# A change to a kernel

A Trainium2 kernel in Tile for eight cores. Each change is traced through the code before it is run; then its result is given, and at the end why.

## The kernel

This version passes the check below. Parts that the changes do not touch are left out, as marked.

~~~python
import concourse.bass as bass
from concourse import mybir
from concourse.masks import make_identity
F32 = mybir.dt.float32
BF = mybir.dt.bfloat16
I32 = mybir.dt.int32
U32 = mybir.dt.uint32
I16 = mybir.dt.int16
AF = mybir.ActivationFunctionType
ALU = mybir.AluOpType
AX = mybir.AxisListType.X
MAGIC = 12582912.0
GROUPS = [list(range(8))]
def input_shard_spec():
    b8 = ("core_a", "core_b", "hbm")
    return {"x": (b8, None, None), "ctx_768": (b8, None, None)}
PE = mybir.EngineType.PE
ACT = mybir.EngineType.Activation
DVE = mybir.EngineType.DVE
POOL = mybir.EngineType.Pool
def head_of(g, hh, m):
    return 8 * g + (m // 2) * 4 + hh * 2 + m % 2
# ... lines 23 to 28 stand in the diff
    def ps(self, shape, dt=F32, name="f"):
        return self.pp.tile(shape, dt, tag="f", name=name, bufs=2)
    def load(self):
        nc, cp, wp, ins = self.nc, self.cp, self.wp, self.ins
        self.ident = cp.tile([128, 128], BF, name="ident")
        make_identity(nc, self.ident[:])
        self.mhalf = cp.tile([128, 1], F32, name="mhalf")
        nc.gpsimd.memset(self.mhalf[:], -0.5)
        self.wz = cp.tile([128, 512], BF, name="wz")
        nc.vector.memset(self.wz[:], 0.0)
        z = cp.tile([128, 1], F32, name="zero1")
        nc.vector.memset(z[:], 0.0)
        z2 = wp.tile([128, 1], F32, name="zero2")
        nc.scalar.activation(z2[:], z[:], AF.Exp)
        self.c = [cp.tile([128, 4, 192], BF, name=f"c_sb{h}") for h in range(2)]
        self.c2 = [cp.tile([128, 4, 2, 64], BF, name=f"c2_{h}") for h in range(2)]
        self.x = [cp.tile([128, 2, 256], BF, name=f"x_sb{b}") for b in range(2)]
        xv = ins["x"][0].rearrange("(l t m) d -> m l t d", t=4, m=4)
        cv = ins["ctx_768"][0].rearrange("(p j) d -> p j d", j=8)
        wkv = ins["L0_xattn_w_kv"]
        wqv = ins["L0_xattn_w_q"].rearrange("(k p) f -> p k f", p=128)
        self.wq = [cp.tile([128, 2, 512], BF, name=f"wq{h}", tag=f"wq{h}") for h in range(2)]
        self.wkv0 = [[cp.tile([128, 512], BF, name=f"w{m}0{h}", tag=f"w{m}0{h}") for h in range(2)] for m in range(2)]
        self.wkv1 = [[cp.tile([128, 512], BF, name=f"w{m}1{h}", tag=f"w{m}1{h}") for h in range(2)] for m in range(2)]
        def ldkv(eng, m, h):
            cs = slice(m * 1024 + h * 512, m * 1024 + h * 512 + 512)
# ... lines 55 to 72 stand in the diff
            return t
        self.bout0 = bcast("bout0", "L0_xattn_b_out")
        self.wout = cp.tile([128, 8, 256], BF, name="wout", tag="wout")
        nc.sync.dma_start(out=self.wout[:], in_=ins["L0_xattn_w_out"].rearrange("(k p) f -> p k f", p=128))
        self.wr = cp.tile([128, 2, 8], BF, name="wr")
        nc.sync.dma_start(out=self.wr[:], in_=ins["L0_ffn_Wr"].rearrange("(k p) f -> p k f", p=128))
        self.br = cp.tile([1, 8], BF, name="br")
        nc.sync.dma_start(out=self.br[:], in_=ins["L0_ffn_br"][:].unsqueeze(0))
        self.w1nat = {}
        for nm in ("q", "v", "o"):
            n = 256 if nm in "qo" else 192
            t = cp.tile([128, 2, n], BF, name=f"l1{nm}w")
            nc.sync.dma_start(out=t[:], in_=ins[f"L1_xattn_{nm}_w"].rearrange("(k p) f -> p k f", p=128))
            self.w1nat[nm] = t
# ... lines 87 to 90 left out
        for t, key in ((self.qbp, "L1_xattn_q_b"), (self.vbp, "L1_xattn_v_b")):
            for b in range(2):
                for a in range(2):
                    src = ins[key][:].rearrange("(g a b c) -> a b c g", g=2, a=2, b=2)[a, b]
                    nc.sync.dma_start(out=t[b * 64 + a * 32:b * 64 + a * 32 + 32, :], in_=src, allow_slow_non_contiguous=True)
        self.win = cp.tile([128, 2, 1024], BF, name="win", tag="win")
        nc.sync.dma_start(out=self.win[:], in_=ins["L1_ffn_W_in"].rearrange("(k p) f -> p k f", p=128))
        self.wo2 = cp.tile([128, 8, 256], BF, name="wo2")
        nc.sync.dma_start(out=self.wo2[:], in_=ins["L1_ffn_W_out"].rearrange("(k p) f -> p k f", p=128))
        self.bin = cp.tile([128, 8], BF, name="bin")
        nc.sync.dma_start(out=self.bin[:], in_=ins["L1_ffn_b_in"][:].rearrange("(t p) -> p t", p=128), allow_slow_non_contiguous=True)
        self.bo2 = bcast("bo2", "L1_ffn_b_out")
    def constants(self):
        nc, cp, wp = self.nc, self.cp, self.wp
# ... lines 105 to 107 left out
        nc.gpsimd.memset(self.onesr[:], 0.0)
        for r in (0, 64):
            nc.gpsimd.memset(self.onesr[r:r + 1, :], 1.0)
        self.ones2 = cp.tile([128, 128], BF, name="ones2")
        nc.gpsimd.memset(self.ones2[:], 0.0)
        for r in (0, 64):
            nc.gpsimd.memset(self.ones2[r:r + 2, :], 1.0)
        self.onesf = cp.tile([1, 128], F32, name="onesf")
        nc.gpsimd.memset(self.onesf[:], 1.0)
        m8 = wp.tile([128, 8], F32, name="m8")
        nc.vector.tensor_reduce(m8[:], self.ident[:].rearrange("p (s d) -> p s d", d=16), axis=AX, op=ALU.max)
        self.mask = cp.tile([128, 4], F32, name="mask")
        nc.vector.tensor_tensor(self.mask[:], m8[:, 0:4], m8[:, 4:8], op=ALU.add)
        self.b1 = cp.tile([128, 2, 256], BF, name="b1g")
# ... lines 122 to 127 stand in the diff
        nc.gpsimd.tensor_copy(self.brf[:], self.br[:])
        self.qbf = cp.tile([128, 2], F32, name="qbf")
        self.vbf = cp.tile([128, 2], F32, name="vbf")
        nc.gpsimd.tensor_copy(self.qbf[:], self.qbp[:])
        nc.gpsimd.tensor_copy(self.vbf[:], self.vbp[:])
        self.vbq = cp.tile([128, 256], BF, name="vbq")
# ... lines 134 to 143 stand in the diff
                nc.gpsimd.tensor_tensor(self.xb[b][:, i, :], self.x[b][:, i, :], self.bout0[:], op=ALU.add)
        self.wop = cp.tile([128, 2, 2, 4, 2, 16], BF, name="wop")
        for f in range(2):
            for b in range(2):
                nc.gpsimd.tensor_copy(self.wop[:, f, b].rearrange("p m t d -> p t m d"),
                                      self.w1nat["o"][:, f, b * 128:(b + 1) * 128].rearrange("p (t m d) -> p t m d", t=2, m=4))
    def alloc(self):
        cp = self.cp
        self.xT = [cp.tile([128, 2, 256], BF, name=f"xT{b}") for b in range(2)]
        self.cT0 = cp.tile([128, 1024], BF, name="cT0")
        self.cT1 = cp.tile([128, 1024], BF, name="cT1")
        self.qT = [[cp.tile([128, 256], BF, name=f"qT{h}{b}", tag=f"qT{h}{b}") for b in range(2)] for h in range(8)]
        self.kT = [cp.tile([128, 1024], BF, name=f"kT{h}", tag=f"kT{h}") for h in range(8)]
        self.va = [[cp.tile([128, 4, 4, 65], BF, name=f"va{q}{c}", tag=f"va{q}{c}") for c in range(2)] for q in range(4)]
        for q in range(4):
# ... lines 159 to 172 stand in the diff
        self.owT = cp.tile([128, 2, 256], BF, name="owT")
        self.oT = [[cp.tile([128, 128], BF, name=f"oT{b}{g}") for g in range(4)] for b in range(2)]
        self.x2n = cp.tile([128, 4, 256], F32, name="x2n")
# ... lines 176 to 182 stand in the diff
        for i, x in enumerate(xs):
            st = wp.tile([128, 6], F32, name="ln_st")
            nc.vector.bn_stats(st[:], x)
            nc.vector.bn_aggr(mv[:, i, :], st[:])
        rs = wp.tile([128, n], F32, name="ln_rs")
# ... lines 188 to 196 stand in the diff
        for i, s in enumerate(src):
            for k in range(nk):
                for h in range(2):
                    r = slice(h * 64, h * 64 + 64)
                    nc.tensor.transpose(ps[h][:, k, i, :], s[r, k * 128:(k + 1) * 128], self.ident[r, h * 64:h * 64 + 64])
# ... lines 202 to 211 stand in the diff
            for d in range(2):
                nc.vector.tensor_copy(self.c2[h][:, :, d, :], self.c[h][:, :, 128:192])
        for e, dst in ((0, self.cT0), (1, self.cT1)):
            p = self.ps([128, 1024], BF, name="ctp")
            for j in range(8):
                src = self.c[j // 4][:, j % 4, 0:128] if e == 0 else self.c2[j // 4][:, j % 4, :, :].rearrange("p a b -> p (a b)")
                nc.tensor.transpose(p[:, j * 128:(j + 1) * 128], src, self.ident[:])
            if e == 0:
                nc.vector.tensor_copy(dst[:], p[:])
            else:
                nc.scalar.copy(dst[:], p[:])
    def warm(self, n):
        nc = self.nc
        p = self.pp.tile([128, 2, 512], F32, tag="s", name="warm", bufs=2)
        for i in range(n):
            nc.tensor.matmul(p[:, i % 2, :], self.wz[:, 0:128], self.wz[:], start=True, stop=True, skip_group_check=True)
    def mm64(self, outs, items):
        nc = self.nc
        first = True
        for i, parts in enumerate(items):
            for l, r, dup in ((p[0], p[1], p[2]) for p in parts if p[2]):
                for h, (lh, rh) in enumerate((l, r)):
                    rows = slice(h * 64, h * 64 + 64)
                    nc.tensor.matmul(outs[h][i], lh[rows], rh[rows], start=first, stop=False, skip_group_check=True)
                first = False
        begun = not first
        for i, parts in enumerate(items):
            full = [p for p in parts if not p[2]]
            for h in range(2):
                for n, p in enumerate(full):
                    nc.tensor.matmul(outs[h][i], p[h][0], p[h][1], start=not begun and i == 0 and n == 0, stop=n == len(full) - 1, skip_group_check=True)
    def l0_q(self, hp, blocks):
        nc = self.nc
        w = self.wq[hp // 4]
        cs = slice((hp % 4) * 128, (hp % 4) * 128 + 128)
        if len(blocks) == 1:
            b = blocks[0]
            p = self.ps([128, 256], name="qp")
            for k in range(2):
                nc.tensor.matmul(p[:], w[:, k, cs], self.xT[b][:, k, :], start=k == 0, stop=k == 1)
            nc.vector.tensor_copy(self.qT[hp][b][:], p[:])
            return
        ps = [self.ps([128, 256], name="qp") for _ in range(2)]
# ... lines 255 to 260 stand in the diff
        w0, w1 = self.wkv0[0][hp // 4], self.wkv1[0][hp // 4]
        sl = [slice(0, 512), slice(512, 1024)]
        ps = [self.ps([128, 512], name="kp") for _ in range(2)]
        self.mm64([[p[:]] for p in ps], [[tuple((w0[:, cs], self.cT0[:, c]) for c in sl) + (False,),
                                          tuple((w1[:, cs], self.cT1[:, c]) for c in sl) + (True,)]])
        nc.vector.tensor_copy(self.kT[hp][:, sl[0]], ps[0][:])
        if act:
            nc.scalar.copy(self.kT[hp][:, sl[1]], ps[1][:])
        else:
            nc.vector.tensor_copy(self.kT[hp][:, sl[1]], ps[1][:])
    def l0_v(self, q, c):
        nc = self.nc
        cs = slice((q % 2) * 256, (q % 2) * 256 + 256)
        w0, w1 = self.wkv0[1][q // 2], self.wkv1[1][q // 2]
        js = [[slice((4 * c + 2 * h + i) * 128, (4 * c + 2 * h + i + 1) * 128) for i in range(2)] for h in range(2)]
        ps = [self.ps([128, 2, 256], name="vp") for _ in range(2)]
        self.mm64([[p[:, i, :] for i in range(2)] for p in ps],
                  [[tuple((self.cT0[:, js[h][i]], w0[:, cs]) for h in range(2)) + (False,),
                    tuple((self.cT1[:, js[h][i]], w1[:, cs]) for h in range(2)) + (True,)] for i in range(2)])
        for h in range(2):
            nc.vector.tensor_copy(self.va[q][c][:, 2 * h:2 * h + 2, :, 0:64], ps[h][:].rearrange("p j (h d) -> p j h d", h=4))
    def scores(self, unit, k):
        nc = self.nc
        layer, pr, b = unit
        s = self.pp.tile([128, 2, 2, 256], F32, tag="s", name="sc", bufs=2)
        for jj in range(2):
            js = slice((2 * k + jj) * 128, (2 * k + jj + 1) * 128)
            for hh in range(2):
                r = slice(hh * 64, hh * 64 + 64)
                if layer == 0:
                    kk, qq = self.kT[pr][r, js], self.qT[pr][b][r, :]
                else:
                    kk, qq = self.vT[pr // 4][r, js], self.q1[pr // 4][b][r, pr % 4, :]
                nc.tensor.matmul(s[:, hh, jj, :], kk, qq, start=True, stop=True, skip_group_check=True)
        return s
    def expo(self, unit, s):
        pt = self.wp.tile([128, 2, 2, 256], BF, name="pt", bufs=5)
        self.nc.scalar.activation(pt[:], s[:], AF.Exp, scale=0.125 if unit[0] == 0 else 0.25)
        return pt
    def av(self, unit, k, pt):
        nc, wp = self.nc, self.wp
        layer, pr, b = unit
        dv = 64 if layer == 0 else 16
        if k == 0:
            self.acc = self.pp.tile([128, 2, 512], F32, tag="acc", name="acc", bufs=1)
        acc = self.acc
        w = 2 * (dv + 1)
        for hh in range(2):
            for jj in range(2):
                j = 2 * k + jj
                for t in range(2):
                    for rg in range(2):
                        r = slice(rg * 64, rg * 64 + 64)
                        if layer == 0:
                            v = self.va[pr // 2][j // 4][r, j % 4, (pr % 2) * 2 + hh, :]
                        else:
                            v = self.ka[j][r, (pr // 4) * 8 + hh * 4 + pr % 4, :]
                        o = hh * w + t * (dv + 1)
                        nc.tensor.matmul(acc[:, rg, o:o + dv + 1], pt[r, hh, jj, t * 128:(t + 1) * 128], v,
                                         start=(k == 0 and hh == 0 and jj == 0 and t == 0), stop=k == 3, skip_group_check=True)
# ... lines 321 to 335 stand in the diff
            o = self.ao1[b][h0 // 4][:, h0 % 4::2, :, :].rearrange("p h t d -> p t h d")
# ... lines 337 to 360 stand in the diff
        nc, wp = self.nc, self.wp
        p = self.ps([128, 2], name="xrp")
        for k in range(2):
            nc.tensor.matmul(p[:, k:k + 1], self.xr[0:1, k * 128:(k + 1) * 128], self.onesf[0:1, 0:1], start=True, stop=True, skip_group_check=True)
        self.xrT = wp.tile([128, 2], F32, name="xrT")
        nc.vector.tensor_copy(self.xrT[:], p[:])
    def route1(self):
        nc, wp, ins = self.nc, self.wp, self.ins
        p = self.ps([1, 8], name="rt")
        for k in range(2):
            nc.tensor.matmul(p[:], self.xrT[:, k:k + 1], self.wrf[:, k, :], start=k == 0, stop=k == 1)
        sc = wp.tile([1, 8], F32, name="rsc")
        nc.vector.tensor_tensor(sc[:], p[:], self.brf[:], op=ALU.add)
        mx = wp.tile([1, 8], F32, name="rmx")
# ... lines 375 to 389 stand in the diff
        for e in range(2):
# ... lines 391 to 397 stand in the diff
    def moe2(self, b):
        nc, wp = self.nc, self.wp
# ... lines 400 to 411 stand in the diff
        for m in range(4):
# ... lines 413 to 418 stand in the diff
        nc = self.nc
        ps = [self.ps([128, 256], name="q1p") for _ in range(2)]
        gs = [slice(g * 128, (g + 1) * 128) for g in range(2)]
        self.mm64([[p[:]] for p in ps], [[tuple((self.qwT[:, k, g], self.x3T[b][:, k, :]) for g in gs) + (False,) for k in range(2)]])
        for g in range(2):
            for m in range(4):
                nc.vector.tensor_scalar(self.q1[g][b][:, m, :], ps[g][:], self.qbf[:, g:g + 1], self.mask[:, m:m + 1], op0=ALU.add, op1=ALU.mult)
    def l1_wT(self, nm):
        nc = self.nc
        w = self.w1nat[nm]
        p = self.ps([128, 2, 256], BF, name="wtp")
        es = ((0, 0), (1, 128)) if nm == "q" else ((0, 0), (1, 64))
        for e, c0 in es:
            for f in range(2):
                nc.tensor.transpose(p[:, e, f * 128:(f + 1) * 128], w[:, f, c0:c0 + 128], self.ident[:])
        for e in range(2):
            for g in range(2):
                if nm == "q":
                    d, r = self.qwT[:, e, g * 128:(g + 1) * 128], slice(0, 128)
                elif e == 0:
# ... lines 439 to 445 left out
    def l1_vT(self, g):
# ... lines 447 to 450 left out
        self.mm64([[p[:]] for p in ps], [[tuple((self.vwT0[:, cs], self.cT0[:, c]) for c in sl) + (False,),
                                          tuple((self.vwT1[:, cs], self.cT1[:, c]) for c in sl) + (True,)]])
        for h in range(2):
            nc.vector.tensor_scalar(self.vT[g][:, sl[h]], ps[h][:], self.vbf[:, g:g + 1], None, op0=ALU.add)
    def l1_ka(self, c):
# ... lines 456 to 458 left out
        self.mm64([[p[:, i, :] for i in range(2)] for p in ps],
                  [[tuple((self.cT0[:, js[h][i]], self.vwT0[:]) for h in range(2)) + (False,),
                    tuple((self.cT1[:, js[h][i]], self.vwT1[:]) for h in range(2)) + (True,)] for i in range(2)])
        for h in range(2):
            for i in range(2):
                nc.vector.tensor_tensor(self.ka[4 * c + 2 * h + i][:, :, 0:16], ps[h][:, i, :].rearrange("p (h d) -> p h d", h=16),
                                        self.vbq[:].rearrange("p (h d) -> p h d", h=16), op=ALU.add)
    def l1_owT(self):
        nc = self.nc
        p = self.ps([128, 2, 256], BF, name="wop_p")
        for f in range(2):
            for b in range(2):
                nc.tensor.transpose(p[:, b, f * 128:(f + 1) * 128], self.wop[:, f, b].rearrange("p m t d -> p (m t d)"), self.ident[:])
        nc.vector.tensor_copy(self.owT[:], p[:])
    def winT_(self, q):
        nc = self.nc
        if q == 0:
            self.winT = [self.cp.tile([128, 4, 256], BF, name=f"winT{i}", tag=f"wq{i}") for i in range(2)]
        p = self.ps([128, 4, 256], BF, name="wip")
        for i in range(4):
            for k in range(2):
# ... lines 480 to 508 stand in the diff
        self.x3, self.xn4, self.x3b = (
            [t[:, i, :] for t in [cp.tile([128, 2, 256], F32, name=f"{nm}{h}", tag=f"{tg}{h}") for h in range(2)] for i in range(2)]
            for nm, tg in (("x3", "x1"), ("xn4", "x2"), ("x3b", "xb")))
        self.am4 = cp.tile([128, 4], F32, name="am4")
    def winq_(self, k):
        nc = self.nc
        p = self.ps([128, 1024], BF, name="wqp")
        for f in range(8):
            nc.tensor.transpose(p[:, f * 128:(f + 1) * 128], self.wqi[f // 2][:, f % 2, k * 128:(k + 1) * 128], self.ident[:])
        for h in range(2):
            nc.vector.tensor_copy(self.winq[k][h][:], p[:, h * 512:(h + 1) * 512])
    def post1a(self, b, g):
        nc = self.nc
        p = self.ps([128, 128], F32, name="o1t")
        for h in range(4):
            for m in range(4):
                r = slice(m * 32, m * 32 + 32)
                nc.tensor.matmul(p[r, h * 32:h * 32 + 32], self.ao1[b][g][r, h, :, :].rearrange("p t d -> p (t d)"), self.ident[r, m * 32:m * 32 + 32],
                                 start=True, stop=True, tile_position=(m * 32, m * 32), skip_group_check=True)
        nc.vector.tensor_copy(self.oT[b][g][:], p[:])
    def post1b(self, g):
        nc, wp = self.nc, self.wp
        p = self.ps([128, 256], name="op1")
# ... lines 532 to 540 stand in the diff
        nc.vector.tensor_reduce(m[:], am, axis=AX, op=ALU.max)
        p = self.ps([1, 128], name="gm_p")
        nc.tensor.transpose(p[:], m[:], self.identf[:])
        mine = cp.tile([1, 1], F32, name=f"gm_mine{tag}")
        nc.vector.tensor_reduce(mine[:], p[:], axis=AX, op=ALU.max)
        every = cp.tile([1, 8, 1], F32, name=f"gm_every{tag}")
        with tc.collective(replica_groups=GROUPS, shared_outs=[every[:]], sems=1) as cc:
            (recv,) = cc.sems
            inc = cc.remote_dma_broadcast_einops(every[:], mine[:], remote_sem=recv, repeat="R p f -> S p R f")
            cc.wait_inc(recv, inc, acquire=[every[:]])
        p = self.ps([128, 8], name="gm_b")
        nc.tensor.matmul(p[:], self.onesf[:], every[:, :, 0], start=True, stop=True)
        g = wp.tile([128, 1], F32, name="gm_g")
        nc.vector.tensor_reduce(g[:], p[:], axis=AX, op=ALU.max)
        nc.vector.tensor_scalar(g[:], g[:], 1e-8, None, op0=ALU.max)
        sc = cp.tile([128, 1], F32, name=f"gm_sc{tag}")
        nc.vector.reciprocal(sc[:], g[:])
        nc.vector.tensor_scalar(sc[:], sc[:], 32767.0, None, op0=ALU.mult)
        inv = cp.tile([128, 1], F32, name=f"gm_inv{tag}")
        nc.vector.tensor_scalar(inv[:], g[:], 1.0 / 32767.0, None, op0=ALU.mult)
        return sc, inv
    def ffn(self):
        nc, wp, cp, tc = self.nc, self.wp, self.cp, self.tc
        self.warm(self.W_X)
        sc, inv = self.gmax(self.am4[:], "x")
        xqT = [cp.tile([128, 2, 256], BF, name=f"xqT{b}") for b in range(2)]
        for b in range(2):
            q = []
            for i in range(2):
                xi = wp.tile([128, 256], I16, name="xi", bufs=4)
                nc.vector.tensor_scalar(xi[:], self.xn4[2 * b + i], sc[:, 0:1], None, op0=ALU.mult)
# ... lines 572 to 574 left out
            self.to_T(q, xqT[b][:], 2)
        sin = cp.tile([128, 8], F32, name="sin")
        nc.vector.tensor_scalar(sin[:], self.wamax[:, 0, :], inv[:, 0:1], None, op0=ALU.mult)
        hid = [cp.tile([128, 512], F32, name=f"hid{f}", tag=f"kT{f}") for f in range(8)]
        hm = cp.tile([128, 8], F32, name="hm")
        for fp in range(4):
            p = self.pp.tile([128, 2, 512], F32, tag="s", name="fp", bufs=2)
            for h in range(2):
# ... lines 583 to 587 left out
                nc.vector.tensor_reduce(hm[:, f:f + 1], hid[f][:], axis=AX, op=ALU.max, apply_absolute_value=True)
        self.warm(self.W_H)
        sc, inv = self.gmax(hm[:], "h")
        hb = []
        for f in range(8):
            hi = wp.tile([128, 512], I16, name="hi", bufs=4)
            if f % 3 == 2:
                nc.scalar.activation(hi[:], hid[f][:], AF.Copy, scale=sc[:, 0:1])
            else:
                nc.vector.tensor_scalar(hi[:], hid[f][:], sc[:, 0:1], None, op0=ALU.mult)
# ... lines 598 to 600 left out
            elif f in (1, 4):
                nc.scalar.copy(b[:], hi[:])
            else:
                nc.vector.tensor_copy(b[:], hi[:])
            hb.append(b)
        ot = [cp.tile([128, 256], BF, name=f"ot{t}") for t in range(4)]
        every = [cp.tile([128, 8, 256], BF, name=f"every{t}", tag=tg) for t, tg in enumerate(("evA", "evB", "wout", "win"))]
        po = [self.ps([128, 256], name=f"fo{t}") for t in range(2)] + [self.pp.tile([128, 2, 512], F32, tag="s", name="fo_s", bufs=2)[:, t, 0:256] for t in range(2)]
        po[0], po[1] = po[0][:], po[1][:]
        for f in range(8):
            for t in range(4):
                nc.tensor.matmul(po[t], hb[f][:, t * 128:(t + 1) * 128], self.wo2q[:, f, :], start=f == 0, stop=f == 7, skip_group_check=True)
        for t in range(4):
            nc.vector.scalar_tensor_tensor(ot[t][:], po[t], inv[:, 0:1], self.x3b[t], op0=ALU.mult, op1=ALU.add)
            with tc.collective(replica_groups=GROUPS, shared_outs=[every[t][:]], sems=1) as cc:
                (recv,) = cc.sems
                inc = cc.remote_dma_broadcast_einops(every[t][:], ot[t][:], remote_sem=recv, repeat="R p f -> S p R f")
# ... lines 618 to 696 stand in the diff
                pts[i] = self.expo(units[i // 4], s.pop(i))
            if 0 <= i - lag < n:
                self.av(units[(i - lag) // 4], (i - lag) % 4, pts.pop(i - lag))
            for fn, a, k in F.pop(i, []):
                fn(*a, **k)
        assert not F, F
        self.ffn()
def kernel(tc, ins, outs):
    with tc.sbuf_pool(name="cp", bufs=1) as cp, tc.sbuf_pool(name="wp", bufs=2) as wp, tc.psum_pool(name="pp", bufs=1) as pp:
        Net(tc, ins, outs, cp, wp, pp).run()
~~~

## The check

Each version is built for the chip and then run in the instruction-level simulator with its race detector on. The run must end, and the outputs must be finite and agree with the reference within bounds. A version can fail by a data race, a semaphore race, a deadlock, NaN or inf, wrong values, a read of memory that it has not written, or a refusal by the build. The simulator fills memory that was never written with NaN and refuses most reads of bytes that still belong to an earlier tile. Tile gives a tile its slot at its first write; tiles of one tag take their slots in the order in which the code first writes them, while other ready work may be reordered; a deadlock over slots is found when the kernel is built. The race detector takes semaphore waits and drains, with what follows from them, as order. Queue order serves between TensorE's matmuls and transposes, except in the row-tile case below; on another engine it does not order a compute instruction's write after an earlier compute instruction's read, whatever the distance. It also counts as data races, when nothing orders them, two engines on one PSUM bank and 32-partition quadrant, reads included; two matmuls from different row tiles of one tiling mode into one bank and quadrant; and two Pool instructions in which different Q7 cores both read or both write the same 16 partitions, the cores being counted from each operand's start partition. A wait on an engine's compute instruction covers its earlier compute instructions. Most reads of SBUF or PSUM bytes last written under another tensor's name are refused, padding included.

## Change 1, to the kernel above

~~~diff
--- before.py
+++ after.py
@@ -23,6 +23,8 @@
 class Net:
     W_X = 16
     W_H = 14
+    NB = 3
+    LEAD = {1: (3, 5), 2: (7, 8, 10, 12), 3: (14, 15), 4: (17, 19, 21, 23), 5: (25, 26), 6: (27, 28, 30, 32), 7: (34, 35)}
     def __init__(self, tc, ins, outs, cp, wp, pp):
         self.tc, self.nc, self.ins, self.out = tc, tc.nc, ins, outs[0]
         self.cp, self.wp, self.pp = cp, wp, pp
@@ -55,18 +57,18 @@
             eng.dma_start(out=self.wkv0[m][h][:], in_=wkv[0:128, cs])
             for o in (0, 64):
                 eng.dma_start(out=self.wkv1[m][h][o:o + 64, :], in_=wkv[128:192, cs])
-        for m in range(4):
-            nc.scalar.dma_start(out=self.x[0][m * 32:m * 32 + 32, :, :], in_=xv[m][:, 0:2, :])
         for h in range(2):
             nc.sync.dma_start(out=self.c[h][:], in_=cv[:, h * 4:h * 4 + 4, :])
+        for m in range(4):
+            (nc.gpsimd if m < 2 else nc.scalar).dma_start(out=self.x[0][m * 32:m * 32 + 32, :, :], in_=xv[m][:, 0:2, :])
+        ldkv(nc.sync, 0, 0)
         nc.scalar.dma_start(out=self.wq[0][:], in_=wqv[:, :, 0:512])
-        ldkv(nc.sync, 0, 0)
+        ldkv(nc.sync, 1, 0)
         for m in range(4):
-            nc.scalar.dma_start(out=self.x[1][m * 32:m * 32 + 32, :, :], in_=xv[m][:, 2:4, :])
-        ldkv(nc.scalar, 1, 0)
+            nc.gpsimd.dma_start(out=self.x[1][m * 32:m * 32 + 32, :, :], in_=xv[m][:, 2:4, :])
         ldkv(nc.sync, 0, 1)
+        nc.sync.dma_start(out=self.wq[1][:], in_=wqv[:, :, 512:1024])
         ldkv(nc.sync, 1, 1)
-        nc.sync.dma_start(out=self.wq[1][:], in_=wqv[:, :, 512:1024])
         def bcast(name, key):
             t = cp.tile([128, 256], BF, name=name)
             nc.sync.dma_start(out=t[:], in_=ins[key][:].partition_broadcast(128))
@@ -122,6 +124,12 @@
         self.b2 = cp.tile([128, 256], BF, name="b2g")
         nc.gpsimd.memset(self.b1[:], 0.0)
         nc.gpsimd.memset(self.b2[:], 0.0)
+        self.ao1 = [[cp.tile([128, 4, 2, 16], BF, name=f"ao1_{b}{g}") for g in range(4)] for b in range(2)]
+        self.ka = [cp.tile([128, 16, 17], BF, name=f"ka{j}") for j in range(8)]
+        for j in range(8):
+            nc.gpsimd.memset(self.ka[j][:, :, 16:17], 1.0)
+    def constants1(self):
+        nc, cp = self.nc, self.cp
         self.wrf = cp.tile([128, 2, 8], F32, name="wrf")
         nc.gpsimd.tensor_copy(self.wrf[:], self.wr[:])
         self.brf = cp.tile([1, 8], F32, name="brf")
@@ -134,10 +142,6 @@
         for g in range(2):
             nc.gpsimd.tensor_copy(self.vbq[:, g * 128:(g + 1) * 128].rearrange("p (b a c) -> p b a c", b=2, a=2),
                                   self.vb[:, g * 128:(g + 1) * 128].rearrange("p (a b c) -> p b a c", b=2, a=2))
-        self.ao1 = [[cp.tile([128, 4, 2, 16], BF, name=f"ao1_{b}{g}") for g in range(4)] for b in range(2)]
-        self.ka = [cp.tile([128, 16, 17], BF, name=f"ka{j}") for j in range(8)]
-        for j in range(8):
-            nc.gpsimd.memset(self.ka[j][:, :, 16:17], 1.0)
         self.xb = [cp.tile([128, 2, 256], F32, name=f"xb{b}", tag=f"xb{b}") for b in range(2)]
         for b in range(2):
             for i in range(2):
@@ -159,14 +163,14 @@
             for c in range(2):
                 self.nc.gpsimd.memset(self.va[q][c][:, :, :, 64:65], 1.0)
         self.den = cp.tile([128, 2, 8, 2, 4], F32, name="den")
-        self.ao = [cp.tile([128, 2, 1024], BF, name=f"ao{b}") for b in range(2)]
+        self.ao = [[cp.tile([128, 2, 512], BF, name=f"ao{b}{h}") for h in range(2)] for b in range(2)]
         self.x1 = [cp.tile([128, 2, 256], F32, name=f"x1{b}", tag=f"x1{b}") for b in range(2)]
         self.x2 = [cp.tile([128, 2, 256], F32, name=f"x2{b}", tag=f"x2{b}") for b in range(2)]
         self.x2b = [cp.tile([128, 2, 256], F32, name=f"x2b{b}") for b in range(2)]
         self.x2T = [cp.tile([128, 2, 256], BF, name=f"x2T{b}") for b in range(2)]
         self.x3T = [cp.tile([128, 2, 256], BF, name=f"x3T{b}") for b in range(2)]
-        self.W1 = cp.tile([128, 2, 2, 256], BF, name="W1g")
-        self.W2 = cp.tile([128, 2, 2, 256], BF, name="W2g")
+        self.W1 = [cp.tile([128, 2, 256], BF, name=f"W1g{e}") for e in range(2)]
+        self.W2 = [cp.tile([128, 2, 256], BF, name=f"W2g{e}") for e in range(2)]
         self.qwT = cp.tile([128, 2, 256], BF, name="qwT")
         self.vwT0 = cp.tile([128, 256], BF, name="vwT0")
         self.vwT1 = cp.tile([128, 256], BF, name="vwT1")
@@ -176,7 +180,7 @@
         self.x2d = self.tc.dram_tile([512, 256], F32, name="x2d")
         self.vT = [cp.tile([128, 1024], BF, name=f"vT{g}") for g in range(2)]
         self.q1 = [[cp.tile([128, 4, 256], BF, name=f"q1_{g}{b}") for b in range(2)] for g in range(2)]
-    def layernorm(self, xs, outs_):
+    def ln_stats(self, xs):
         nc, wp = self.nc, self.wp
         n = len(xs)
         mv = wp.tile([128, n, 2], F32, name="ln_mv")
@@ -188,9 +192,10 @@
         ve = wp.tile([128, n], F32, name="ln_ve")
         nc.gpsimd.tensor_scalar(ve[:], mv[:, :, 1], 1e-5, None, op0=ALU.add)
         nc.gpsimd.tensor_tensor(rs[:], ve[:], self.mhalf[:].to_broadcast([128, n]), op=ALU.pow)
+        return mv, rs
+    def ln_norm(self, xs, outs_, st):
         for i, (x, o) in enumerate(zip(xs, outs_)):
-            nc.vector.tensor_scalar(o, x, mv[:, i, 0:1], rs[:, i:i + 1], op0=ALU.subtract, op1=ALU.mult)
-        return mv, rs
+            self.nc.vector.tensor_scalar(o, x, st[0][:, i, 0:1], st[1][:, i:i + 1], op0=ALU.subtract, op1=ALU.mult)
     def to_T(self, src, dst, nk):
         nc = self.nc
         ps = [self.ps([128, nk, 2, 64], BF, name="trp") for _ in range(2)]
@@ -202,10 +207,15 @@
         dv = dst.rearrange("p k (i h c) -> p k i h c", i=2, h=2)
         for h in range(2):
             nc.vector.tensor_copy(dv[:, :, :, h, :], ps[h][:])
-    def ln_x(self, b):
-        xn = self.wp.tile([128, 2, 256], BF, name="xn")
-        self.layernorm([self.x[b][:, i, :] for i in range(2)], [xn[:, i, :] for i in range(2)])
-        self.to_T([xn[:, i, :] for i in range(2)], self.xT[b][:], 2)
+    def ln_x(self, b, step):
+        xs = [self.x[b][:, i, :] for i in range(2)]
+        if step == 0:
+            self.lx = self.ln_stats(xs)
+        elif step == 1:
+            self.xn_x = self.wp.tile([128, 2, 256], BF, name="xn")
+            self.ln_norm(xs, [self.xn_x[:, i, :] for i in range(2)], self.lx)
+        else:
+            self.to_T([self.xn_x[:, i, :] for i in range(2)], self.xT[b][:], 2)
     def ctx_T(self):
         nc = self.nc
         for h in range(2):
@@ -255,6 +265,8 @@
         self.mm64([[p[:]] for p in ps], [[((w[:, k, cs], self.xT[0][:, k, :]), (w[:, k, cs], self.xT[1][:, k, :]), False) for k in range(2)]])
         for b in range(2):
             nc.vector.tensor_copy(self.qT[hp][b][:], ps[b][:])
+    def l0_qB(self):
+        self.l0_q(0, [1])
     def l0_k(self, hp, act=False):
         nc = self.nc
         cs = slice((hp % 4) * 128, (hp % 4) * 128 + 128)
@@ -321,15 +333,14 @@
         if k < 3:
             return
         a = wp.tile([128, 2 * w], F32, name=f"accs{layer}")
-        with self.tc.high_priority():
-            nc.vector.tensor_copy(a[:], acc[:, 0, 0:2 * w])
-            nc.vector.tensor_tensor(a[:], a[:], acc[:, 1, 0:2 * w], op=ALU.add)
+        nc.vector.tensor_copy(a[:], acc[:, 0, 0:2 * w])
+        nc.vector.tensor_tensor(a[:], a[:], acc[:, 1, 0:2 * w], op=ALU.add)
         av = a[:].rearrange("p (h t d) -> p t h d", h=2, t=2)
         nc.vector.tensor_copy(self.den[:, layer, pr, :, 2 * b:2 * b + 2], av[:, :, :, dv].rearrange("p t h -> p h t"))
         rc = wp.tile([128, 2, 2, 1], F32, name="rc")
         nc.vector.reciprocal(rc[:], av[:, :, :, dv:dv + 1])
         if layer == 0:
-            o = self.ao[b][:, :, pr * 128:(pr + 1) * 128].rearrange("p t (h d) -> p t h d", h=2)
+            o = self.ao[b][pr // 4][:, :, (pr % 4) * 128:(pr % 4) * 128 + 128].rearrange("p t (h d) -> p t h d", h=2)
         else:
             g, m = pr // 4, pr % 4
             h0 = head_of(g, 0, m)
@@ -337,24 +348,28 @@
         nc.vector.tensor_tensor(o, av[:, :, :, 0:dv], rc[:].to_broadcast([128, 2, 2, dv]), op=ALU.mult)
     def post0a(self, b, half):
         if half == 0:
-            self.aT = self.wp.tile([128, 8, 256], BF, name="aT", bufs=1)
-        self.to_T([self.ao[b][:, i, half * 512:(half + 1) * 512] for i in range(2)], self.aT[:, half * 4:(half + 1) * 4, :], 4)
+            self.aT = [self.wp.tile([128, 4, 256], BF, name=f"aT{h}", bufs=1) for h in range(2)]
+        self.to_T([self.ao[b][half][:, i, :] for i in range(2)], self.aT[half][:], 4)
     def post0b(self, b, part):
         nc, wp = self.nc, self.wp
         if part == 0:
             self.op = [self.ps([128, 256], name="op") for _ in range(2)]
         for i in range(2):
             for k in range(4 * part, 4 * part + 4):
-                nc.tensor.matmul(self.op[i][:], self.aT[:, k, i * 128:(i + 1) * 128], self.wout[:, k, :], start=k == 0, stop=k == 7)
+                nc.tensor.matmul(self.op[i][:], self.aT[part][:, k % 4, i * 128:(i + 1) * 128], self.wout[:, k, :], start=k == 0, stop=k == 7)
         if part == 0:
             return
         for i in range(2):
             nc.vector.tensor_tensor(self.x1[b][:, i, :], self.op[i][:], self.xb[b][:, i, :], op=ALU.add)
-        self.xn0 = wp.tile([128, 2, 256], BF, name="xn")
-        mv, rs = self.layernorm([self.x1[b][:, i, :] for i in range(2)], [self.xn0[:, i, :] for i in range(2)])
+        self.ln0 = self.ln_stats([self.x1[b][:, i, :] for i in range(2)])
+    def post0n(self, b):
+        nc, wp = self.nc, self.wp
+        mv, rs = self.ln0
         if b == 0:
             self.xr = wp.tile([1, 256], F32, name="xr")
             nc.vector.tensor_scalar(self.xr[:], self.x1[0][0:1, 0, :], mv[0:1, 0, 0:1], rs[0:1, 0:1], op0=ALU.subtract, op1=ALU.mult)
+        self.xn0 = wp.tile([128, 2, 256], BF, name="xn")
+        self.ln_norm([self.x1[b][:, i, :] for i in range(2)], [self.xn0[:, i, :] for i in range(2)], self.ln0)
     def post0c(self, b):
         self.to_T([self.xn0[:, i, :] for i in range(2)], self.x2T[b][:], 2)
     def route0(self):
@@ -375,15 +390,14 @@
         nc.vector.max(mx[:], sc[:])
         ix = wp.tile([1, 8], U32, name="rix")
         nc.vector.max_index(ix[:], mx[:], sc[:])
-        for e in range(2):
-            r = nc.sync.value_load(ix[0:1, e:e + 1], min_val=0, max_val=7)
-            ds = bass.ds(r, 1)
-            nc.sync.dma_start(out=self.W1[:, e, :, :], in_=ins["L0_ffn_W1"][ds].rearrange("o (k p) f -> p (o k) f", p=128))
+        for e, eng in enumerate((nc.sync, nc.gpsimd)):
+            ds = bass.ds(eng.value_load(ix[0:1, e:e + 1], min_val=0, max_val=7), 1)
+            eng.dma_start(out=self.W1[e][:], in_=ins["L0_ffn_W1"][ds].rearrange("o (k p) f -> p (o k) f", p=128))
             for h in (0, 64):
-                nc.sync.dma_start(out=self.b1[h:h + 1, e, :], in_=ins["L0_ffn_b1"][ds])
-            nc.sync.dma_start(out=self.W2[:, e, :, :], in_=ins["L0_ffn_W2"][ds].rearrange("o (k p) f -> p (o k) f", p=128))
+                eng.dma_start(out=self.b1[h:h + 1, e, :], in_=ins["L0_ffn_b1"][ds])
+            eng.dma_start(out=self.W2[e][:], in_=ins["L0_ffn_W2"][ds].rearrange("o (k p) f -> p (o k) f", p=128))
             for h in (0, 64):
-                nc.sync.dma_start(out=self.b2[h + e:h + e + 1, :], in_=ins["L0_ffn_b2"][ds])
+                eng.dma_start(out=self.b2[h + e:h + e + 1, :], in_=ins["L0_ffn_b2"][ds])
     def moe1(self, b):
         nc, wp = self.nc, self.wp
         self.hT = wp.tile([128, 4, 256], BF, name="moeh")
@@ -391,7 +405,7 @@
             ps = [self.ps([128, 256], name="mh") for _ in range(2)]
             fs = [slice(f * 128, (f + 1) * 128) for f in range(2)]
             self.mm64([[p[:]] for p in ps],
-                      [[tuple((self.W1[:, e, k, f], self.x2T[b][:, k, :]) for f in fs) + (False,) for k in range(2)]
+                      [[tuple((self.W1[e][:, k, f], self.x2T[b][:, k, :]) for f in fs) + (False,) for k in range(2)]
                        + [tuple((self.b1[:, e, f], self.onesr[:]) for f in fs) + (True,)]])
             for f in range(2):
                 nc.scalar.activation(self.hT[:, 2 * e + f, :], ps[f][:], AF.Gelu)
@@ -400,12 +414,11 @@
         ps = [self.ps([128, 256], name="mo") for _ in range(2)]
         ts = [slice(i * 128, (i + 1) * 128) for i in range(2)]
         self.mm64([[p[:]] for p in ps],
-                  [[tuple((self.hT[:, ef, t], self.W2[:, ef // 2, ef % 2, :]) for t in ts) + (False,) for ef in range(4)]
+                  [[tuple((self.hT[:, ef, t], self.W2[ef // 2][:, ef % 2, :]) for t in ts) + (False,) for ef in range(4)]
                    + [((self.ones2[:], self.b2[:]),) * 2 + (True,)]])
         for i in range(2):
             nc.vector.scalar_tensor_tensor(self.x2[b][:, i, :], ps[i][:], 0.5, self.x1[b][:, i, :], op0=ALU.mult, op1=ALU.add)
-        self.xn1 = wp.tile([128, 2, 256], BF, name="xn")
-        self.layernorm([self.x2[b][:, i, :] for i in range(2)], [self.xn1[:, i, :] for i in range(2)])
+        self.ln1 = self.ln_stats([self.x2[b][:, i, :] for i in range(2)])
         for i in range(2):
             nc.gpsimd.tensor_tensor(self.x2b[b][:, i, :], self.x2[b][:, i, :], self.ob[:], op=ALU.add)
         dv = self.x2d[:, :].rearrange("(l t m) d -> m l t d", t=4, m=4)
@@ -413,6 +426,9 @@
             nc.sync.dma_start(out=dv[m][:, 2 * b:2 * b + 2, :], in_=self.x2b[b][m * 32:m * 32 + 32, :, :])
         if b == 1:
             nc.sync.dma_start(out=self.x2n[:], in_=self.x2d[:, :].rearrange("(g p) d -> p g d", p=128))
+    def pre1n(self, b):
+        self.xn1 = self.wp.tile([128, 2, 256], BF, name="xn")
+        self.ln_norm([self.x2[b][:, i, :] for i in range(2)], [self.xn1[:, i, :] for i in range(2)], self.ln1)
     def pre1a(self, b):
         self.to_T([self.xn1[:, i, :] for i in range(2)], self.x3T[b][:], 2)
     def pre1b(self, b):
@@ -480,29 +496,33 @@
                 f = q * 4 + i
                 nc.tensor.transpose(p[:, i, k * 128:(k + 1) * 128], self.win[:, k, f * 128:(f + 1) * 128], self.ident[:])
         nc.vector.tensor_copy(self.winT[q][:], p[:])
-    def wquant(self):
+    def wq_scale(self, m):
         nc, cp, wp = self.nc, self.cp, self.wp
-        self.wamax = cp.tile([128, 2, 8], F32, name="wamax")
-        sc = cp.tile([128, 2, 8], F32, name="wsc")
-        self.wqi = [cp.tile([128, 2, 256], BF, name=f"wqi{i}", tag=f"w{i // 2}0{i % 2}") for i in range(4)]
-        self.wo2q = cp.tile([128, 8, 256], BF, name="wo2q")
-        for m in range(2):
-            am = self.wamax[:, m, :]
-            for h in range(2):
-                src = self.winT[h][:] if m == 0 else self.wo2[:, h * 4:h * 4 + 4, :]
-                nc.vector.tensor_reduce(am[:, h * 4:h * 4 + 4], src, axis=AX, op=ALU.max, apply_absolute_value=True)
-            nc.vector.tensor_scalar(am, am, 1e-8, None, op0=ALU.max)
-            nc.vector.reciprocal(sc[:, m, :], am)
-            nc.vector.tensor_scalar(sc[:, m, :], sc[:, m, :], 127.0, None, op0=ALU.mult)
-            nc.vector.tensor_scalar(am, am, 1.0 / 127.0, None, op0=ALU.mult)
-            for f in range(8):
-                src = self.winT[f // 4][:, f % 4, :] if m == 0 else self.wo2[:, f, :]
-                t = wp.tile([128, 256], I16, name="wqt")
-                nc.vector.tensor_scalar(t[:], src, sc[:, m, f:f + 1], 127.0, op0=ALU.mult, op1=ALU.min)
-                if m == 0:
-                    nc.vector.tensor_scalar(self.wqi[f // 2][:, f % 2, :], t[:], -128.0, None, op0=ALU.max)
-                else:
-                    nc.vector.tensor_scalar(self.wo2q[:, f, :], t[:], -128.0, am[:, f:f + 1], op0=ALU.max, op1=ALU.mult)
+        if m == 0:
+            self.wamax = cp.tile([128, 2, 8], F32, name="wamax")
+            self.wsc = cp.tile([128, 2, 8], F32, name="wsc")
+            self.wqi = [cp.tile([128, 2, 256], BF, name=f"wqi{i}", tag=f"w{i // 2}0{i % 2}") for i in range(4)]
+            self.wo2q = cp.tile([128, 8, 256], BF, name="wo2q")
+        am, sc = self.wamax[:, m, :], self.wsc[:, m, :]
+        for h in range(2):
+            src = self.winT[h][:] if m == 0 else self.wo2[:, h * 4:h * 4 + 4, :]
+            nc.vector.tensor_reduce(am[:, h * 4:h * 4 + 4], src, axis=AX, op=ALU.max, apply_absolute_value=True)
+        nc.vector.tensor_scalar(am, am, 1e-8, None, op0=ALU.max)
+        nc.vector.reciprocal(sc, am)
+        nc.vector.tensor_scalar(sc, sc, 127.0, None, op0=ALU.mult)
+        nc.vector.tensor_scalar(am, am, 1.0 / 127.0, None, op0=ALU.mult)
+    def wq_round(self, m, fs):
+        nc, wp = self.nc, self.wp
+        for f in fs:
+            src = self.winT[f // 4][:, f % 4, :] if m == 0 else self.wo2[:, f, :]
+            t = wp.tile([128, 256], I16, name="wqt")
+            nc.vector.tensor_scalar(t[:], src, self.wsc[:, m, f:f + 1], 127.0, op0=ALU.mult, op1=ALU.min)
+            if m == 0:
+                nc.vector.tensor_scalar(self.wqi[f // 2][:, f % 2, :], t[:], -128.0, None, op0=ALU.max)
+            else:
+                nc.vector.tensor_scalar(self.wo2q[:, f, :], t[:], -128.0, self.wamax[:, m, f:f + 1], op0=ALU.max, op1=ALU.mult)
+    def ffn_alloc(self):
+        nc, cp = self.nc, self.cp
         self.winq = [[cp.tile([128, 512], BF, name=f"winq{k}{h}", tag=f"w{k}1{h}") for h in range(2)] for k in range(2)]
         self.binf = cp.tile([128, 8], F32, name="binf")
         nc.gpsimd.tensor_copy(self.binf[:], self.bin[:])
@@ -532,9 +552,12 @@
         for b in range(2):
             nc.tensor.matmul(p[:], self.oT[b][g][:], self.owT[:, b, :], start=b == 0, stop=b == 1)
         nc.vector.tensor_tensor(self.x3[g], p[:], self.x2n[:, g, :], op=ALU.add)
-        self.layernorm([self.x3[g]], [self.xn4[g]])
+        self.ln4 = self.ln_stats([self.x3[g]])
+        nc.gpsimd.tensor_tensor(self.x3b[g], self.x3[g], self.bo2[:], op=ALU.add)
+    def post1c(self, g):
+        nc = self.nc
+        self.ln_norm([self.x3[g]], [self.xn4[g]], self.ln4)
         nc.vector.tensor_reduce(self.am4[:, g:g + 1], self.xn4[g], axis=AX, op=ALU.max, apply_absolute_value=True)
-        nc.gpsimd.tensor_tensor(self.x3b[g], self.x3[g], self.bo2[:], op=ALU.add)
     def gmax(self, am, tag):
         nc, wp, cp, tc = self.nc, self.wp, self.cp, self.tc
         m = wp.tile([128, 1], F32, name="gm_m")
@@ -618,79 +641,90 @@
                 cc.wait_inc(recv, inc, acquire=[every[t][:]])
             nc.sync.dma_start(out=self.out[:, t * 128:(t + 1) * 128, :].rearrange("r p d -> p r d"), in_=every[t][:])
     def run(self):
-        A, B = 0, 1
         with self.tc.manual_schedule(engines={PE, ACT, DVE, POOL}):
             self.load()
             self.alloc()
-            self.warm(10)
+            self.warm(8)
+            self.ln_x(0, 0)
             self.ctx_T()
-            self.ln_x(0)
+            self.ln_x(0, 1)
             self.l0_k(0, act=True)
-            self.l0_q(0, [A])
-            self.ln_x(1)
+            self.ln_x(0, 2)
+            self.l0_q(0, [0])
+            self.ln_x(1, 0)
             self.constants()
-        with self.tc.manual_schedule(engines={PE, ACT, POOL}):
             self.main()
     def main(self):
         A, B = 0, 1
-        units = []
-        for hp in range(2):
-            units += [(0, hp, A), (0, hp, B)]
-        units += [(0, hp, A) for hp in range(2, 8)] + [(0, hp, B) for hp in range(2, 8)]
+        NB = self.NB
+        units = [(0, hp, b) for hp in range(NB) for b in (A, B)]
+        units += [(0, hp, A) for hp in range(NB, 8)] + [(0, hp, B) for hp in range(NB, 8)]
         units += [(1, p, A) for p in range(8)] + [(1, p, B) for p in range(8)]
         n = 4 * len(units)
         F = {}
         def at(slot, fn, *a, **k):
             F.setdefault(slot, []).append((fn, a, k))
         at(0, self.l0_v, 0, 0)
-        at(1, self.l0_q, 0, [B])
+        at(1, self.ln_x, 1, 1)
         at(1, self.l0_v, 0, 1)
-        first = {hp: min(4 * i for i, u in enumerate(units) if u[:2] == (0, hp)) for hp in range(8)}
-        q = []
+        at(2, self.ln_x, 1, 2)
+        at(2, self.l0_qB)
         for hp in range(1, 8):
+            f = min(4 * i for i, u in enumerate(units) if u[:2] == (0, hp))
+            d = self.LEAD[hp]
+            at(d[0], self.l0_k, hp)
+            at(d[1], self.l0_q, hp, [A, B])
+            assert max(d[0], d[1]) < f - 1, (hp, f)
             if hp % 2 == 0:
-                q += [(self.l0_k, hp), (self.l0_q, hp, [A, B]), (self.l0_v, hp // 2, 0), (self.l0_v, hp // 2, 1)]
-            else:
-                q += [(self.l0_k, hp), (self.l0_q, hp, [A, B])]
-        slots = [3, 4] + [6, 8, 10, 12] + [13, 14] + [16, 17, 19, 20] + [22, 23] + [25, 26, 28, 29] + [31, 32]
-        for s, it in zip(slots, q):
-            at(s, *it)
-        at(32, self.l1_wT, "q")
-        at(33, self.l1_wT, "v")
-        at(34, self.l1_owT)
+                at(d[2], self.l0_v, hp // 2, 0)
+                at(d[3], self.l0_v, hp // 2, 1)
+                assert max(d[2], d[3]) < f + 1, (hp, f)
+        at(12, self.constants1)
         a0 = max(4 * i for i, u in enumerate(units) if u[0] == 0 and u[2] == A) + 4
         b0 = max(4 * i for i, u in enumerate(units) if u[0] == 0 and u[2] == B) + 4
+        at(a0 - 8, self.l1_wT, "q")
+        at(a0 - 7, self.l1_wT, "v")
+        at(a0 - 6, self.l1_owT)
+        at(a0 - 3, self.l1_vT, 0)
+        at(a0 + 1, self.l1_ka, 0)
+        at(a0 + 2, self.l1_ka, 1)
+        at(a0 + 10, self.l1_vT, 1)
         for z, b in ((a0, A), (b0, B)):
-            at(z + 2, self.post0a, b, 0)
+            at(z - 4, self.post0a, b, 0)
+            at(z + 4, self.post0b, b, 0)
             at(z + 3, self.post0a, b, 1)
-            at(z + 5, self.post0b, b, 0)
-            at(z + 6, self.post0b, b, 1)
+            at(z + 5, self.post0b, b, 1)
+            at(z + 7, self.post0n, b)
             if b == A:
-                at(z + 9, self.route0)
-                at(z + 10, self.route1)
-            at(z + 10, self.post0c, b)
-            at(z + 16 if b == A else z + 12, self.moe1, b)
-            at(z + 18 if b == A else z + 14, self.moe2, b)
-            at(z + 21 if b == A else z + 18, self.pre1a, b)
-            at(z + 22 if b == A else z + 20, self.pre1b, b)
-        at(a0 + 11, self.l1_vT, 0)
-        at(a0 + 12, self.l1_ka, 0)
-        at(a0 + 13, self.l1_ka, 1)
-        at(a0 + 14, self.l1_vT, 1)
-        at(b0 + 6, self.winT_, 0)
-        at(b0 + 8, self.winT_, 1)
-        at(b0 + 8, self.wquant)
-        at(b0 + 33, self.winq_, 0)
-        at(b0 + 35, self.winq_, 1)
+                at(z + 8, self.route0)
+                at(z + 9, self.route1)
+            at(z + 9, self.post0c, b)
+            y = z + 12 if b == A else z + 11
+            at(y, self.moe1, b)
+            at(y + 2, self.moe2, b)
+            at(y + 4, self.pre1n, b)
+            at(y + 5, self.pre1a, b)
+            at(y + 6, self.pre1b, b)
+        at(b0 + 18, self.winT_, 0)
+        at(b0 + 19, self.winT_, 1)
+        for i in range(2):
+            at(b0 + 20 + i, self.wq_scale, i)
+        for i in range(8):
+            at(b0 + 22 + i, self.wq_round, 0, [i])
+            at(b0 + 22 + i, self.wq_round, 1, [i])
+        at(b0 + 31, self.ffn_alloc)
+        at(b0 + 32, self.winq_, 0)
+        at(b0 + 34, self.winq_, 1)
         for g in range(4):
             at(b0 + 8 * (g + 1) + 3, self.post1a, A, g)
             z = b0 + 32 + 8 * (g + 1)
             at(z + 2, self.post1a, B, g)
             at(z + 3, self.post1b, g)
+            at(z + 5, self.post1c, g)
         s = {0: self.scores(units[0], 0)}
         pts = {}
         lag = 1
-        for i in range(n + 12):
+        for i in range(n + 8):
             if i + 1 < n:
                 s[i + 1] = self.scores(units[(i + 1) // 4], (i + 1) % 4)
             if i < n:
~~~

### Trace

1. The hunks in order.
- `Net`: constants `NB = 3` and `LEAD`.
- `load`: DMAs move between the SP, ACT and Pool queues (`x`, `wkv`), and `wq[1]` comes earlier on its queue.
- `constants` is split: `ao1` and the `ka` memsets come earlier, and `wrf` to `wop` go to `constants1`.
- `alloc`: `ao`, `W1` and `W2` become lists of tiles.
- `layernorm` becomes `ln_stats` and `ln_norm`; `ln_x` gets three steps; `l0_qB` is new.
- `av` loses `high_priority` and indexes the split `ao`.
- `post0a`/`post0b` use a split `aT`; `post0n` is new.
- `route1`: expert 1 is loaded from the Pool queue.
- `moe1`/`moe2`: new indices; `pre1n` is new.
- `wquant` is split into `wq_scale`, `wq_round` and `ffn_alloc`.
- `post1b` is split, with `post1c` new.
- `run`/`main`: DVE joins the fixed order for the whole kernel, and many slots change.

2. Units. With `NB = 3`, indices 0 to 5 are hp 0 to 2 with A and B alternating. Indices 6 to 10 are hp 3 to 7 A, 11 to 15 are hp 3 to 7 B, 16 to 23 are layer 1 A, and 24 to 31 are layer 1 B. So `a0 = 4*10+4 = 44`, `b0 = 64`, `n = 128`.

3. LEAD against use. Slot i emits scores i+1, then expo i, then av i-1, then the fillers.
- hp1: f = 8, fillers 3 and 5; the first score is emitted at slot 7.
- hp2: f = 16, k and q at 7 and 8, v at 10 and 12; av starts at 17.
- hp3: f = 24, 14 and 15. hp4: f = 28, 17, 19, 21, 23.
- hp5: f = 32, 25 and 26. hp6: f = 36, 27, 28, 30, 32. hp7: f = 40, 34 and 35.
Every assert holds, and each `kT`, `qT` and `va` precedes its first reader. For hp 0 B, scores 4 are emitted at slot 3; slot 2 runs `ln_x(1, 2)` and then `l0_qB`. `va[0][1]`, from slot 1, is first read by av 2 at slot 3.

4. The remaining slots.
- A: `post0a` 40 and 47, `post0b` 48 and 49, `post0n` 51, `route0` 52, then `route1` and `post0c` 53, `moe1` 56, `moe2` 58, `pre1n` 60, `pre1a` 61, `pre1b` 62.
- B: 60, 67, 68, 69, 71, 73, 75, 77, 79, 80, 81.
- Layer 1 preparation: `l1_wT` 36 and 37, `l1_owT` 38, `l1_vT` 41 and 54, `l1_ka` 45 and 46.
Scores 64 are emitted at slot 63, after `q1` (62) and `vT[0]` (41). Scores 96 are emitted at 95, after `q1` B (81). The last filler, `post1c` for g = 3, is at 64+32+32+5 = 133, inside `range(136)`, so `assert not F` holds.

5. Can a filler take a slot of tag "f" while `post0b` holds both? `self.op` takes both buffers at z+4 and is released by the `x1` adds at z+5. Slots 48, 49, 68 and 69 hold nothing but `post0b`, and scores and av use tags "s" and "acc". No wait on a later release arises.

6. DVE is now in program order. Could a tile kept across slots block it? `ln_mv`, `ln_rs` and `xn` have two buffers. The open spans from stats to norm are the prologue's `ln_x(0, 0)` to `(0, 1)`, then `ln_x(1, 0)` to slot 1, 49 to 51, 58 to 60, 69 to 71, 77 to 79, and 107+8g to 109+8g. None overlap, so each third first write finds a tile whose last reader is earlier in the code. `xn` lives in the prologue from `ln_x(0, 1)` to `ln_x(0, 2)`, then 1 to 2, 51 to 53, 60 to 61, 71 to 73, 79 to 80, again disjoint. `self.lx` is overwritten by `ln_x(1, 0)` only after `ln_x(0, 1)` has used it. With PE, ACT, DVE and Pool all in one emission order that never needs a later release, no cycle among them appears in the printed lines.

7. Split `ao` and `aT`. `self.ao[b][pr // 4][:, :, (pr % 4) * 128:...]` fills half 0 from hp 0 to 3. For A, hp 3 is unit 6, and its last av is at slot 28, before `post0a` at 40. For B, it is unit 11, last av at 48, before 60. Half 1 ends at 44 and 64, before 47 and 67. `to_T` gets [128,512] sources and a [128,4,256] destination, which fits `nk = 4`. `aT[part][:, k % 4, ...]` gives k = 4..7 the rows 0..3 of half 1. `aT` has one buffer per half: B writes half 0 at 60 and A's last read is at 49. Closed.

8. `route1`. For e = 1 the register is loaded on the Pool engine and used only by that engine's DMAs, so no register crosses engines. `W1[e][:]` is [128,2,256], matching `p (o k) f`. These copies neither cast nor transpose; the Trainium skill (DMA: Bandwidth & Descriptors) makes transpose the HWDGE-only form, so issue from GpSimd is legal. `b1` and `b2` are zeroed by Pool memsets in `constants`, and later DMAs write other rows per expert; Tile draws the order from the accesses. Does Pool's wait for `ix` close a loop? `ix` needs DVE's `max_index`, which needs PE's route matmuls at 53 and `xrT` from 52. `wrf` and `brf` were written by Pool at slot 12. Nothing there lies behind the Pool wait.

9. `constants1` at slot 12. Its readers are `wop` at 38, `vbf` at 41, `vbq` at 45, `xb` at 49, `wrf` and `brf` at 53 and `qbf` at 62, all later. Its body uses only `nc` and `cp`, both bound. `ao1` is first used in layer 1, and the ones column of `ka` is written in `constants`. On the Pool copies, the operands start at partition 0, so each core stays on its own partitions.

10. `load`. The `x` pieces go out on Pool and ACT into disjoint 32-partition rows. They were issued without a cast from an HWDGE queue, which cannot cast, so the dtypes agree on Pool as well. `bn_stats` waits on the tile's DMAs through Tile. `constants1` reads the same `x` later.

11. Quantisation. `winT_` runs at 82 and 83, `wq_scale` at 84 and 85, `wq_round` at 86 to 93, `ffn_alloc` at 95, `winq_` at 96 and 98. `wamax` and `wsc` are created at m = 0 before m = 1 uses them. Rounding reads `am` after its 1/127 scaling, the same value as in the old loop. `wqi` takes the tags of `wkv0` and `winq` those of `wkv1`, whose last projection readers are `l0_k` at 34 and `l0_v` at 32. `winT` takes those of `wq`, last read at 35. `x3`, `xn4` and `x3b` reuse `x1`, `x2` and `xb`; they are first written at 107, and the last reads of the old tiles are `moe2` at 77, `pre1n` at 79 and `post0b` at 69.

12. `post1a(A, g)` at 75+8g follows the last av of head pair 2g+1 at 72+8g; for B it is 106+8g after 104+8g. `x2n` comes from `moe2(B)` at 77 through `x2d`, before 107. `post1c` writes each `am4` column by 133, before `gmax`.

13. `ffn` under fixed DVE order: the loops emit each PSUM writer before its DVE reader and reuse tags afterwards. Where `cc.wait_inc` executes is not printed, but the broadcast and its wait precede the reader in the emission. Space: the split tiles have the same total bytes.

14. Forecast: no fault found. The riskiest new access is the register-addressed Pool DMA in `route1`, closed by `ds = bass.ds(eng.value_load(...), 1)` with `eng.dma_start` on that same engine. Next is fixed DVE order, closed by the disjoint spans of step 6. Some doubt stays with the unprinted collective internals. The version is expected to pass.

Verdict before the run: it passes the check (chance of passing: 80 in 100).

### Result

The version passed the check.

## Why change 1 passed

A near version deadlocked:

~~~text
concourse.bass_interp.DeadlockException: Deadlock detected!
Tile k1p_1855 (needed by I-1857, InstMatmult from kernel.py::245) is waiting for a slot of tag 'f' of pool 'pp' (bufs=2); all of that tag's slots are held by op_1768, op_1769.
If the tiles on a line above must be live at the same time, raise bufs= for their tag or give some of them another tag.
Core 0, ins I-1858, InstMatmult from kernel.py::245 deadlocked waiting for instruction I-1857, InstMatmult from kernel.py::245 to start in instruction I-1858
Core 0, ins I-1859, InstMatmult from kernel.py::245 deadlocked waiting for instruction I-1858, InstMatmult from kernel.py::245 to start in instruction I-1859
[cut]
~~~

From that version to this one:

~~~diff
--- before.py
+++ after.py
@@ -692,13 +692,13 @@
         for z, b in ((a0, A), (b0, B)):
             at(z - 4, self.post0a, b, 0)
-            at(z - 2, self.post0b, b, 0)
+            at(z + 4, self.post0b, b, 0)
             at(z + 3, self.post0a, b, 1)
-            at(z + 4, self.post0b, b, 1)
-            at(z + 6, self.post0n, b)
+            at(z + 5, self.post0b, b, 1)
+            at(z + 7, self.post0n, b)
             if b == A:
-                at(z + 7, self.route0)
-                at(z + 8, self.route1)
-            at(z + 8, self.post0c, b)
-            y = z + 13 if b == A else z + 10
+                at(z + 8, self.route0)
+                at(z + 9, self.route1)
+            at(z + 9, self.post0c, b)
+            y = z + 12 if b == A else z + 11
             at(y, self.moe1, b)
             at(y + 2, self.moe2, b)
~~~

The place most easily broken is tag "f" of `pp`, which has two buffers (`bufs=2`). `post0b` with `part == 0` takes both: `self.op = [self.ps([128, 256], name="op") for _ in range(2)]`. They are released only after part 1, whose `x1` adds read them. PE is in a fixed order, so any filler between the two parts that asks for an "f" tile waits for a release that stands behind it on PE.

The near version had part 0 at `z - 2` and part 1 at `z + 4`. For A that is 42 to 48. In between stand `l1_ka` at 45 and 46 and `post0a(b, 1)` at 47, all of which use tag "f". Its message says just this: `k1p_1855` waits for tag 'f', whose slots are held by `op_1768` and `op_1769`. The lines that name the tiles of `l1_ka` are left out, but between 42 and 48 the only other filler that takes tag "f" is `post0a`, whose tiles are named `trp`; so `k1p_1855` belongs to `l1_ka`.

Here the lines are `at(z + 4, self.post0b, b, 0)` and `at(z + 5, self.post0b, b, 1)`: 48 and 49, 68 and 69. No other filler has slots 48, 49, 68 or 69, and `scores` and `av` use tags "s" and "acc". The rule comes from the message and from the fixed order in the code: tiles that together hold all the buffers of a tag must not span another first write of that tag when their release stands behind that write in the fixed order.

On a chip. No chip run of this version is shown, and a pass in the simulator leaves that open.

The trace in hindsight. The forecast was right, and step 5 decided it: it asked about the two "f" buffers held by `post0b` and closed it with slots 48, 49, 68 and 69, which recount correctly. Step 14 ranked the Pool DMA of `route1` as riskiest; the near version's run shows that the hold of step 5 was the sharper risk. 

Two statements of the trace, in steps 8 and 11, are false, both without effect on the result. Step 8 says that the later DMAs "write other rows per expert": that holds for `b2`, written at row `h + e`, but `b1[h:h + 1, e, :]` takes rows 0 and 64 for both experts, and only the index `e` in the free dimension keeps them apart. Step 11 says that `x3`, `xn4` and `x3b` are first written at 107: `xn4` is first written by `post1c` at 109, which is later still than the last read of `x2` at 79. Steps 8 and 10 rest partly on inputs whose dtypes are not printed; the pass settles that these DMAs build. Step 13 left the collective internals open; the pass settles them for the simulator only.

To carry over. When slots of a fixed engine order are moved, list for each tile kept across slots every filler between its first write and its last reader that takes the same tag, and compare the number of tiles of that tag that must be live at the same time, the filler's included, with `bufs`.
